# A change to a kernel

A Trainium2 kernel in Tile for eight cores. Each change is traced through the code before it is run; then its result is given, and at the end why.

## The kernel

This version passes the check below. Parts that the changes do not touch are left out, as marked.

~~~python
import concourse.tile as tile
from concourse import bass, mybir
from concourse.libnrt import ArmIdentity, fabric_of
AF = mybir.ActivationFunctionType
OP = mybir.AluOpType
ET = mybir.EngineType
BF = mybir.dt.bfloat16
I16 = mybir.dt.int16
F32 = mybir.dt.float32
F32R = mybir.dt.float32r
ALL = ("core_a", "core_b", "hbm")
NB, N, D, TAPS, PAD = 2, 512, 128, 17, 8
MASK_NEG, SINK_NEG = -9000000000000000.0, -1000000000.0
def input_shard_spec():
    return {"x": (ALL, None, None), "adj": (ALL, None, None)}
class Bank:
    def __init__(self, shape, dt, name):
        self.shape, self.dt, self.name = shape, dt, name
        self.users, self.ap, self.spare = 0, None, 0
class Step:
    def __init__(self, ways, reads, writes, bias, lag):
        self.tilt, self.hold, self.pick = 0, 0, -1
        self.ways, self.reads, self.writes, self.bias, self.lag = ways, reads, writes, bias, lag
        self.eng, self.cost, self.fn = ways[0]
        self.deps, self.succ = {}, []
        self.banks = [k for k in reads if isinstance(k, Bank)]
class Plan:
    LAT = {("PE", "PE"): 0, ("V", "V"): 127, ("A", "A"): 142, ("G", "G"): 98, ("G", "V"): 80, ("V", "G"): 190, ("V", "A"): 128,
           ("A", "V"): 152, ("A", "G"): 70, ("V", "PE"): 150}
    def __init__(self):
        self.steps, self.seen_w, self.seen_r, self.bias = [], {}, {}, 0
    def add(self, ways, reads=(), writes=(), lag=0):
        s = Step(ways, list(reads), list(writes), self.bias, lag)
        for k in s.reads:
            for w in self.seen_w.get(k, ()):
                s.deps[w] = True
        for k in s.writes:
            for r in self.seen_r.get(k, ()):
                s.deps[r] = True
            if isinstance(k, Bank):
                for w in self.seen_w.get(k, ()):
                    s.deps[w] = True
        for k in s.reads:
            self.seen_r.setdefault(k, []).append(s)
        for k in s.writes:
            if isinstance(k, Bank):
                self.seen_w[k] = [s]
                self.seen_r[k] = []
            else:
                self.seen_w.setdefault(k, []).append(s)
        for k in set(s.reads + s.writes):
            if isinstance(k, Bank):
                k.users += 1
        s.deps.pop(s, None)
        self.steps.append(s)
        return s
    def lat(self, a, b):
        return a.lag + self.LAT.get((a, b), 200 if a == "PE" else 170 if b == "PE" else 140)
# ... lines 59 to 135 left out
    def emit(self, order, alloc):
        for s, w, t, got in order:
            for k, i in got:
                k.ap = alloc(k, i)
            w[2]()
GH = "nmpT{}"
YH = "n{}"
GATE = (0, 0)
ONE_S = (1, 1)
ADD_M = (1, 1)
HALF = (1, 1)
FORM = "AA"
TILT = []
HOLD = []
PICK = []
GATHERS = [[(0, 4)], [(0, 2), (2, 4)]]
def kernel(tc, ins, outs):
    nc = tc.nc
    V, S, T, G = nc.vector, nc.scalar, nc.tensor, nc.gpsimd
    out = outs[0]
    PIECES = 3
    with tc.sbuf_pool(name="const", bufs=1) as cp, tc.psum_pool(name="banks", bufs=1) as pp:
        def const(shape, dt, name):
            return cp.tile(shape, dt, name=name)
        land = const([128, 8, NB, 512], BF, "land")
        with tc.collective(replica_groups=[list(range(8))], shared_outs=[land[:]], sems=PIECES) as cc, \
                tc.manual_schedule():
            body(tc, nc, V, S, T, G, ins, out, const, pp, land, cc)
def body(tc, nc, V, S, T, G, ins, out, const, pp, land, cc):
    idle = const([128, 512], BF, "idle")
    V.memset(idle[:], 0.0)
    ident = const([128, 128], BF, "ident")
    ones = const([128, 128], BF, "ones")
    V.memset(ones[:], 1.0)
    G.affine_select(out=ident[:], in_=ones[:], compare_op=OP.is_equal, fill=0.0, base=0,
                    pattern=[[-1, 128]], channel_multiplier=1)
# ... lines 172 to 182 left out
    WN = const([128, D], BF, "WN")
# ... lines 184 to 189 left out
    def tokens(src):
        return src.rearrange("(h p k) d -> p h k d", h=2, k=2)
    def tiles(dst):
        return dst.rearrange("p (h k) d -> p h k d", h=2)
    def row(q, t, i, name):
        q(out=t[i:i + 1, :], in_=ins["L0_gnn_" + name][None, :])
# ... lines 196 to 213 left out
    V.memset(nhalf[:], -0.5)
    warm = const([128, 4], F32, "warm")
    S.activation(warm[:], nhalf[:], AF.Exp)
    root = const([128, 2], BF, "root")
    V.memset(root[0:64], 0.07177734375 / 64)
    V.memset(root[64:128], ((4e-5 * D) ** 0.5 - 0.07177734375) / 64)
    sinkc = const([128, 1], F32, "sinkc")
    V.memset(sinkc[:], SINK_NEG)
    Wrep = const([128, 96], BF, "Wrep")
    V.memset(Wrep[:], 0.0)
    hpad = const([128, NB, 2, 266], BF, "hpad")
    V.memset(hpad[:, :, :, 0:4], 0.0)
    V.memset(hpad[:, :, :, 260:], 0.0)
    zS = [const([128, 4, 129], BF, f"zS{b}") for b in range(NB)]
    R = [const([96, 512], F32R, f"R{b}") for b in range(NB)]
    L = [const([96, 512], F32R, f"L{b}") for b in range(NB)]
    for b in range(NB):
        V.memset(zS[b][:, :, 128:129], 1.0)
        if not b:
            V.memset(R[b][32:64].bitcast(F32), -1.0)
            V.memset(L[b][0:32].bitcast(F32), -1.0)
    cen = const([128, 128], BF, "cen")
    cenm = const([128, 128], BF, "cenm")
    plan = Plan()
    def dcost(n, x=1.0):
        return 65 + n / 0.96 / x
    def acost(n, aps=0, sb=0):
        return (93 if sb else 51) + 0.833 * n + 93 * aps
    def dve(n, fn, r, w, x=1.0):
        plan.add([("V", dcost(n, x), fn)], r, w)
    def act(n, fn, r, w, aps=0, sb=0):
        plan.add([("A", acost(n, aps, sb), fn)], r, w)
    def pool(cost, fn, r, w, lag=0):
        plan.add([("G", cost, fn)], r, w, lag)
    def pe(n, fn, r, w):
        plan.add([("PE", 0.514 * n, fn)], r, w)
    def evac(n, dst, src, r, w, x=1.0):
        plan.add([("V", dcost(n, x), lambda: V.tensor_copy(dst, src())), ("A", acost(n), lambda: S.copy(dst, src()))], r, w)
    def either(n, fn, r, w, x=1.0):
        plan.add([("V", dcost(n, x), lambda: fn(V)), ("G", (2.2 if x > 1 else 2.4) * n + 30, lambda: fn(G))], r, w)
    def mm(bank, sub, lhsT, rhs, start, stop, n, r):
        pe(n, lambda: T.matmul(sub(bank.ap), lhsT=lhsT, rhs=rhs, start=start, stop=stop, skip_group_check=True),
           r, [bank])
    def load_vc():
        for k, (dst, src) in enumerate(((vC[0:3, :], ins["L0_gnn_b_ih"].rearrange("(g p) -> g p", p=128)),
                                        (vC[3:6, :], ins["L0_gnn_b_hh"].rearrange("(g p) -> g p", p=128)),
                                        (vC[6:7, :], ins["L1_gnn_wai"][:, :]), (vC[7:8, :], ins["L1_gnn_waj"][:, :]),
                                        (vC[8:9, :], ins["L1_gnn_bW"][None, :]), (bab[0:1, 0:1], ins["L1_gnn_bai"][None, :]),
                                        (bab[0:1, 1:2], ins["L1_gnn_baj"][None, :]))):
            pool(500, lambda dst=dst, src=src: G.dma_start(out=dst, in_=src), [], ["vC" if k < 5 else "bab"], 2000)
    def stay_warm():
        for k in range(4):
            p = Bank([128, 512], F32, f"warm{k}")
            p.spare = 2
            mm(p, whole, idle[:, 0:128], idle[:], True, True, 512, ["warm"])
    def warm_up():
        p = Bank([128, 512], F32, "warmps")
        for k in range(4):
            mm(p, whole, idle[:, 0:128], idle[:], True, True, 512, [])
    whole = lambda ap: ap[:]
    xT = [const([128, 512], BF, f"xT{b}") for b in range(NB)]
    msg = [const([128, 4, 128], BF, f"msg{b}") for b in range(NB)]
    wmT = const([128, 128], BF, "wmT")
    def tposes(bank, srcs, r, n=128, k=128):
        def go():
            for i, s in enumerate(srcs):
                T.transpose(bank.ap[:, i] if len(srcs) > 1 else bank.ap[:], s, ident[0:k, 0:k])
        pe(n * len(srcs), go, r, [bank])
    def x_front(b):
        p = Bank([128, 4, 128], BF, f"xTp{b}")
        tposes(p, [xN[:, b, j] for j in range(4)], [f"x{b}"])
        evac(512, xT[b][:], lambda: p.ap[:].rearrange("p j q -> p (j q)"), [p], [f"xT{b}"], 2)
    def wse_prep():
        p = Bank([128, 3], BF, "wsep")
        tposes(p, [wse[:]], ["wse"], 3, 3)
        dve(9, lambda: V.tensor_copy(Wrep[:].rearrange("c (k w) -> c k w", w=32)[:, :, 0:3],
                                     p.ap[:].unsqueeze(1).broadcast_to([128, 3, 3])), [p], ["Wrep"])
    def sim(b):
        p2 = Bank([96, 512], F32, f"SS{b}")
# ... lines 293 to 303 left out
    def wm_prep():
        p = Bank([128, 128], BF, "wmp")
        tposes(p, [wmN[:]], ["wm"])
        evac(128, wmT[:], lambda: p.ap[:], [p], ["wmT"], 2)
    bmb = const([128, 128], BF, "bmb")
    def bm_prep():
        p = Bank([128, 128], F32, "bmp")
        mm(p, whole, ones[:], bmrow[:], True, True, 128, ["bm"])
        evac(128, bmb[:], lambda: p.ap[:], [p], ["bmb"])
    def message(b):
        p = Bank([128, 4, 128], F32, f"msgp{b}")
        def go():
            if not ADD_M[b]:
                T.matmul(p.ap[:], lhsT=ones[:], rhs=bmrow[:].unsqueeze(1).broadcast_to([128, 4, 128]),
                         start=True, stop=False, skip_group_check=True)
            for j in range(4):
                T.matmul(p.ap[:, j], lhsT=xT[b][:, 128 * j:128 * j + 128], rhs=wmT[:], start=(ADD_M[b] and j == 0),
                         stop=(j == 3), skip_group_check=True)
# ... lines 322 to 326 left out
            plan.add([("V", dcost(512, 4), lambda: V.tensor_scalar(msg[b][:], pre[:], 0.0, None, OP.max)),
                      ("A", acost(512, 0, 1), lambda: S.activation(msg[b][:], pre[:], AF.Relu))], [f"pre{b}"], [f"msg{b}"])
# ... lines 329 to 331 left out
                      ("V", dcost(512), lambda: V.tensor_scalar(msg[b][:], p.ap[:], 0.0, None, OP.max))], [p], [f"msg{b}"])
# ... lines 333 to 339 left out
                def go(i=i, pa=pa, h=h):
                    for j in range(4):
                        T.transpose(pa.ap[:, i, j], adjN[:, b, j].rearrange("p (h q k) -> p h k q", h=2, k=2)[:, h, i],
                                    ident[:])
# ... lines 344 to 379 left out
        p1 = Bank([128, 128], BF, "w1p")
# ... lines 381 to 386 left out
            def go(p=pw, k0=k0, kn=kn):
                for k in range(kn):
                    T.matmul(p.ap[:, k], lhsT=c2v[:, k0 + k], rhs=dg2[:], start=(k == 0), stop=True,
                             skip_group_check=True)
# ... lines 391 to 396 left out
    PARTS = [[(0, 256), (256, 512)] if HALF[b] else [(0, 512)] for b in range(NB)]
    def conv(b):
# ... lines 399 to 413 left out
        ue, to = [const([128, 256], F32, f"{nm}{b}") for nm in ("ue", "to")]
# ... lines 415 to 424 left out
        plan.add([("V", dcost(256, 4) + 63, lambda: V.tensor_scalar(ck[:, 0], hp(ve[:]), bi[:, 1:2], 0.0, OP.add, OP.max)),
                  ("A", acost(256, 1, 1), lambda: S.activation(ck[:, 0], hp(ve[:]), AF.Relu, bias=bi[:, 1:2]))],
                 [f"ve{b}", "bi"], every)
        for t, (lo, hi) in enumerate(PARTS[b]):
            conv_part(b, t, lo // 2, hi // 2, mix, t2, vo, ck)
    def conv_part(b, t, lo, hi, mix, t2, vo, ck):
        n = hi - lo
        q = Bank([128, n], F32, f"cs{b}{t}")
        for a in range(9):
            lhsT, key = (wsum[:, a], "wsum") if a < 8 else (w2T[:, 16], "w2T4")
            mm(q, whole, lhsT, mix[:, a + lo:a + hi], a == 0, a == 8, n, [key, f"mix{b}"])
        dve(n + 64, lambda: V.scalar_tensor_tensor(vo[:, lo:hi], q.ap[:], bi[:, 1:2], t2[:, lo:hi], OP.add, OP.add),
            [q, "bi", f"t2{b}"], [f"vo{b}{t}"])
        dst = ck[:, 1, lo // 128:hi // 128]
        src = vo[:, lo:hi].rearrange("d (h p) -> d h p", p=128)
        plan.add([("V", dcost(n, 4), lambda: V.tensor_scalar(dst, src, 0.0, None, OP.max)),
                  ("A", acost(n, 0, 1), lambda: S.activation(dst, src, AF.Relu))], [f"vo{b}{t}"], [f"xcT{b}{t}"])
    wihT = const([128, 2, 3, 128], BF, "wihT")
    whhT = const([128, 3, 128], BF, "whhT")
    WT = const([128, 128], BF, "WT")
    vi = const([128, 1], BF, "vi")
    vj = const([128, 128], BF, "vj")
    vi8 = const([128, 1], BF, "vi8")
    vj8 = const([128, 128], BF, "vj8")
    vj2 = const([128, 128], BF, "vj2")
    C8 = const([128, 1], F32, "C8")
    bWb = const([128, 128], BF, "bWb")
    bWrep = const([128, 128], BF, "bWrep")
    Cc = const([128, 1], F32, "Cc")
    cab = const([128, 2], F32, "cab")
    brz0 = const([128, 2], F32, "brz0")
# ... lines 456 to 458 left out
    def gate_prep():
        for h in range(2):
            p = Bank([128, 3, 128], BF, f"wih{h}")
            tposes(p, [wihN[:, g, 128 * h:128 * h + 128] for g in range(3)], ["wih"])
            evac(384, wihT[:, h], lambda p=p: p.ap[:], [p], [f"wihT{h}"], 2)
        dve(128, lambda: V.tensor_scalar(whhN[:, 2], whhN[:, 2], 0.5, None, OP.mult), ["whh"], ["whhh"], 4)
        p2 = Bank([128, 3, 128], BF, "whhp")
        tposes(p2, [whhN[:, g] for g in range(3)], ["whh", "whhh"])
        evac(384, whhT[:], lambda: p2.ap[:], [p2], ["whhT"], 2)
        p3 = Bank([128, 9], BF, "vCp")
        tposes(p3, [vC[:]], ["vC"], 9, 9)
        dve(9, lambda: V.tensor_copy(cb[:], p3.ap[:]), [p3], ["cb"])
        dve(2, lambda: V.tensor_tensor(brz0[:], cb[:, 0:2], cb[:, 3:5], OP.add), ["cb"], ["brz0"])
        dve(2, lambda: V.tensor_scalar(brz[:], brz0[:], 0.5, None, OP.mult), ["brz0"], ["brz"])
        dve(2, lambda: V.tensor_scalar(bn[:, 1:2], cb[:, 5:6], 0.5, None, OP.mult), ["cb"], ["bn1"])
        dve(2, lambda: V.tensor_tensor(bn[:, 0:1], cb[:, 2:3], bn[:, 1:2], OP.add), ["cb", "bn1"], ["bn0"])
    def attn_prep():
        p = Bank([128, 128], F32, "WTp")
        mm(p, whole, WN[:], cen[:], True, True, 128, ["W", "cen"])
        evac(128, WT[:], lambda: p.ap[:], [p], ["WT"])
        p2 = Bank([128, 2], F32, "vvp")
        mm(p2, whole, WN[:], cb[:, 6:8], True, True, 10, ["W", "cb"])
        if "B" in FORM:
            dve(1, lambda: V.tensor_copy(vi[:], p2.ap[:, 0:1]), [p2], ["vi"])
            dve(128, lambda: V.tensor_copy(vj[:], p2.ap[:, 1:2].broadcast_to([128, 128])), [p2], ["vj"])
        if "A" in FORM:
            dve(1, lambda: V.tensor_scalar(vi8[:], p2.ap[:, 0:1], 0.8, None, OP.mult), [p2], ["vi8"])
            dve(128, lambda: V.tensor_scalar(vj8[:], p2.ap[:, 1:2].broadcast_to([128, 128]), 0.8, None, OP.mult), [p2], ["vj8"])
            dve(128, lambda: V.tensor_scalar(vj2[:], p2.ap[:, 1:2].broadcast_to([128, 128]), 0.2, None, OP.mult), [p2], ["vj2"])
        dve(128, lambda: V.tensor_copy(bWrep[:], cb[:, 8:9].broadcast_to([128, 128])), ["cb"], ["bWrep"])
        p3 = Bank([128, 136], F32, "bWp")
        def go():
            T.matmul(p3.ap[:, 0:128], lhsT=bWrep[:], rhs=cen[:], start=True, stop=True, skip_group_check=True)
            T.matmul(p3.ap[:, 128:130], lhsT=bWrep[:], rhs=cb[:, 6:8], start=False, stop=False, skip_group_check=True)
            T.matmul(p3.ap[:, 128:130], lhsT=ones[:], rhs=bab[:], start=False, stop=True, skip_group_check=True)
        pe(150, go, ["bWrep", "cb", "bab", "cen"], [p3])
        evac(128, bWb[:], lambda: p3.ap[:, 0:128], [p3], ["bWb"])
        dve(2, lambda: V.tensor_copy(cab[:], p3.ap[:, 128:130]), [p3], ["cab"])
        dve(1, lambda: V.tensor_tensor(Cc[:], cab[:, 0:1], cab[:, 1:2], OP.add), ["cab"], ["Cc"])
        if "A" in FORM:
            dve(1, lambda: V.tensor_scalar(C8[:], Cc[:], 0.8, None, OP.mult), ["Cc"], ["C8"])
    x1T = [const([128, 512], BF, f"x1T{b}") for b in range(NB)]
    x1 = [const([128, 4, 128], BF, f"x1{b}") for b in range(NB)]
    SQ = float(D) ** 0.5
    def gru(b):
        tiles_ = [const([128, 512], BF, f"{nm}{b}") for nm in ("tr", "tz", "q", "zm", "w", "n", "e", "x3")]
        if GATE[b]:
            x3 = tiles_[-1]
            plan.add([("V", dcost(512, 4), lambda: V.tensor_scalar(x3[:], xT[b][:], 3.0, None, OP.mult)),
                      ("G", 1452, lambda: G.tensor_scalar(x3[:], xT[b][:], 3.0, None, OP.mult))], [f"xT{b}"], [f"x3{b}"])
        for t, (lo, hi) in enumerate(PARTS[b]):
            gru_part(b, t, lo, hi, *tiles_)
    def gru_part(b, u, lo, hi, tr, tz, q, zm, w, n, e, x3):
        c, N_, B = slice(lo, hi), hi - lo, f"{b}{u}"
        for dst, name, g in ((tr, "r", 0), (tz, "z", 1)):
            p = Bank([128, N_], F32, f"{name}{B}")
            p.spare = 1
            mm(p, whole, wihT[:, 1, g], nmpT[b][:, c], True, False, N_, ["wihT1", f"nmpT{b}"])
            mm(p, whole, whhT[:, g], xT[b][:, c], False, False, N_, ["whhT", f"xT{b}"])
            mm(p, whole, wihT[:, 0, g], xcT[b][:, c], False, True, N_, ["wihT0", f"xcT{B}"])
            act(N_, lambda p=p, dst=dst, g=g: S.activation(dst[:, c], p.ap[:], AF.Tanh, scale=0.5, bias=brz[:, g:g + 1]),
                [p, "brz"], [f"t{name}{B}"], 1)
        pg = Bank([128, N_], F32, f"ghn{B}")
        pg.spare = 1
        mm(pg, whole, whhT[:, 2], xT[b][:, c], True, True, N_, ["whhT", f"xT{b}", GH.format(b)])
        dve(N_ + 64, lambda: V.scalar_tensor_tensor(q[:, c], pg.ap[:], bn[:, 1:2], tr[:, c], OP.add, OP.mult),
            [f"tr{B}", pg, "bn1"], [f"q{B}"])
        more = GATE[b]
        if not more:
            dve(N_, lambda: V.tensor_scalar(zm[:, c], tz[:, c], -1.0, None, OP.add), [f"tz{B}"], [f"zm{B}"], 4)
            dve(N_, lambda: V.scalar_tensor_tensor(w[:, c], tz[:, c], 3.0, xT[b][:, c], OP.add, OP.mult),
                [f"tz{B}", f"xT{b}"], [f"wx{B}"])
            terms = [(w, f"wx{B}", cen), (e, f"e{B}", cenm)]
        else:
            plan.add([("V", dcost(N_, 2), lambda: V.tensor_tensor(w[:, c], tz[:, c], xT[b][:, c], OP.mult)),
                      ("G", 1107 * N_ / 512, lambda: G.tensor_tensor(w[:, c], tz[:, c], xT[b][:, c], OP.mult))],
                     [f"tz{B}", f"xT{b}"], [f"wx{B}"])
            zm, terms = tz, [(x3, f"x3{b}", cen), (w, f"wx{B}", cen), (n, f"n{B}", cen), (e, f"e{B}", cenm)]
        pi = Bank([128, N_], F32, f"gin{B}")
        pi.spare = 1
        mm(pi, whole, wihT[:, 1, 2], nmpT[b][:, c], True, False, N_, ["wihT1", f"nmpT{b}", GH.format(b)])
        mm(pi, whole, whhT[:, 2], xT[b][:, c], False, False, N_, ["whhT", f"xT{b}"])
        mm(pi, whole, wihT[:, 0, 2], xcT[b][:, c], False, False, N_, ["wihT0", f"xcT{B}"])
        mm(pi, whole, ident[:], q[:, c], False, True, N_, [f"q{B}"])
        act(N_, lambda: S.activation(n[:, c], pi.ap[:], AF.Tanh, bias=bn[:, 0:1]), [pi, "bn0"], [f"n{B}"], 1)
        dve(N_, lambda: V.tensor_tensor(e[:, c], zm[:, c], n[:, c], OP.mult), [f"tz{B}" if more else f"zm{B}", f"n{B}"], [f"e{B}"], 2)
        for h in range(lo // 256, hi // 256):
            K = f"{b}{h}"
            py = Bank([128, 2, 129], F32, f"y{K}")
            for k, (src, key, wt) in enumerate(terms):
                def go(src=src, wt=wt, k=k, py=py, h=h):
                    for i in range(2):
                        c0 = 256 * h + 128 * i
                        T.matmul(py.ap[:, i, 0:128], lhsT=src[:, c0:c0 + 128], rhs=wt[:], start=(i == 0 and k == 0),
                                 stop=(k == len(terms) - 1), skip_group_check=True)
                    if not k:
                        T.matmul(py.ap[:, :, 128], lhsT=ones[:], rhs=root[:], start=False, stop=True,
                                 skip_group_check=True)
                pe(256 if k else 300, go, [key, "cen", "cenm", YH.format(B)] if k < len(terms) - 1 else [key], [py])
            ss, r = [const([128, 2], F32, f"{nm}{K}") for nm in ("ss", "rb")]
            for i in range(2):
                junk = const([128, 129], BF, f"junk{K}{i}")
                act(129, lambda i=i, junk=junk, ss=ss, py=py: S.activation(junk[:], py.ap[:, i], AF.Square, scale=1 / SQ,
                                                                          accum_out=ss[:, i:i + 1]), [py], [f"ss{K}"], 1)
            pool(664, lambda r=r, ss=ss: G.tensor_tensor(r[:], ss[:], nhalf[:, 0:2], OP.pow), [f"ss{K}"], [f"rb{K}"])
            dve(256, lambda h=h, r=r, py=py: V.tensor_tensor(
                x1[b][:, 2 * h:2 * h + 2], py.ap[:, :, 0:128], r[:].unsqueeze(2).broadcast_to([128, 2, 128]), OP.mult),
                [py, f"rb{K}"], [f"x1{K}"])
            pt = Bank([128, 2, 128], BF, f"x1Tp{K}")
            tposes(pt, [x1[b][:, 2 * h + i] for i in range(2)], [f"x1{K}"])
            evac(256, x1T[b][:, 256 * h:256 * h + 256], lambda pt=pt: pt.ap[:].rearrange("p a b -> p (a b)"), [pt],
                 [f"x1T{b}{h}"], 2)
    negm = [const([128, 4, N], BF, f"negm{b}") for b in range(NB)]
    yo = [land[:, 0, b].rearrange("p (j d) -> p j d", j=4) for b in range(NB)]
    def mask(b):
        for j in range(4):
            plan.add([("G", 1880, lambda j=j: G.tensor_scalar(negm[b][:, j], adjN[:, b, j], 0.0, MASK_NEG, OP.is_le, OP.mult)),
                      ("V", dcost(512, 4), lambda j=j: V.tensor_scalar(negm[b][:, j], adjN[:, b, j], 0.0, MASK_NEG,
                                                                       OP.is_le, OP.mult))], [f"adj{b}"], [f"ng{b}{j}"])
    def attn(b):
        form = FORM[b]
        vjx, vix, cx, kj, ki, kc = (vj, vi, Cc, "vj", "vi", "Cc") if form == "B" else (vj8, vi8, C8, "vj8", "vi8", "C8")
        X1T = [f"x1T{b}0", f"x1T{b}1"]
        def natural(sub, lhsT, r, start, stop):
            for h in range(2):
                mm(sub, lambda ap, h=h: ap[:, 256 * h:256 * h + 256], lhsT,
                   x1T[b][:, 256 * h:256 * h + 256].rearrange("d (k p) -> d p k", k=2), start and not h, stop, 256,
                   r + ([f"x1T{b}{h}"] if start else X1T))
        ajb = Bank([128, 512], F32, f"ajb{b}")
        natural(ajb, vjx[:], [kj], True, True)
        ajS = const([128, 512], BF, f"ajS{b}")
        if form == "A":
            evac(512, ajS[:], lambda: ajb.ap[:], [ajb], [f"ajS{b}"])
        pai = Bank([128, 4], F32, f"ai{b}")
        def go():
            for j in range(4):
                T.matmul(pai.ap[:, j:j + 1], lhsT=x1T[b][:, 128 * j:128 * j + 128], rhs=vix[:], start=(j == 0),
                         stop=(j == 3), skip_group_check=True)
        pe(200, go, [ki] + X1T, [pai])
        ai = const([128, 4], F32, f"aiS{b}")
        dve(66, lambda: V.tensor_scalar(ai[:], pai.ap[:], cx[:], None, OP.add), [pai, kc], [f"ai{b}"])
        for h in range(2):
            pz = Bank([128, 2, 128], F32, f"zz{b}{h}")
            def goz(pz=pz, h=h):
                for j in range(2):
                    c0 = 256 * h + 128 * j
                    T.matmul(pz.ap[:, j], lhsT=x1T[b][:, c0:c0 + 128], rhs=WT[:], start=(j == 0),
                             stop=(j == 1), skip_group_check=True)
            pe(256, goz, ["WT", f"x1T{b}{h}"], [pz])
            dve(256, lambda pz=pz, h=h: V.tensor_tensor(zS[b][:, 2 * h:2 * h + 2, 0:128], pz.ap[:],
                                                        bWb[:].unsqueeze(1).broadcast_to([128, 2, 128]), OP.add),
                [pz, "bWb"], [f"zS{b}"])
        for h in range(2):
            K = f"{b}{h}"
            mx, u, m0, M, b1, b2, sk, den, ss, rb = [
                const([128, 2], F32, f"{nm}{K}") for nm in
                ("mx", "u", "m0", "M", "b1", "b2", "sk", "den", "ssb", "rrb")]
            ws = [const([128, 512], F32, f"w{K}{i}") for i in range(2)]
            prs = [const([128, 512], BF, f"pr{K}{i}") for i in range(2)]
            a2 = ai[:, 2 * h:2 * h + 2]
            if form == "B":
                for i in range(2):
                    dve(530, lambda i=i, ws=ws, mx=mx, h=h: V.tensor_tensor_reduce(
                        ws[i][:], ajb.ap[:], negm[b][:, 2 * h + i], scale=1.0, scalar=-3e38, op0=OP.add, op1=OP.max,
                        accum_out=mx[:, i:i + 1]), [ajb, f"ng{b}{2 * h + i}"], [f"mx{K}", f"w{K}{i}"])
                dve(8, lambda u=u, mx=mx, a2=a2: V.tensor_tensor(u[:], mx[:], a2, OP.add), [f"mx{K}", f"ai{b}"], [f"u{K}"])
                dve(8, lambda u=u, m0=m0: V.scalar_tensor_tensor(m0[:], u[:], 0.2, u[:], OP.mult, OP.max), [f"u{K}"], [f"m0{K}"])
                dve(8, lambda M=M, m0=m0: V.tensor_scalar(M[:], m0[:], SINK_NEG, None, OP.max), [f"m0{K}"], [f"M{K}"])
                dve(8, lambda b1=b1, a2=a2, M=M: V.tensor_tensor(b1[:], a2, M[:], OP.subtract), [f"M{K}", f"ai{b}"], [f"b1{K}"])
                dve(8, lambda b2=b2, a2=a2, M=M: V.scalar_tensor_tensor(b2[:], a2, 0.2, M[:], OP.mult, OP.subtract),
                    [f"M{K}", f"ai{b}"], [f"b2{K}"])
                act(2, lambda sk=sk, M=M: S.activation(sk[:], M[:], AF.Exp, bias=sinkc[:], scale=-1.0), [f"M{K}"], [f"sk{K}"])
                for i in range(2):
                    p1, p2 = [const([128, 512], BF, f"{nm}{K}{i}") for nm in ("p1", "p2")]
                    act(512, lambda p1=p1, w=ws[i], b1=b1, i=i: S.activation(p1[:], w[:], AF.Exp, bias=b1[:, i:i + 1]),
                        [f"w{K}{i}", f"b1{K}"], [f"p1{K}{i}"], 1, 1)
                    act(512, lambda p2=p2, w=ws[i], b2=b2, i=i: S.activation(p2[:], w[:], AF.Exp, bias=b2[:, i:i + 1], scale=0.2),
                        [f"w{K}{i}", f"b2{K}"], [f"p2{K}{i}"], 1, 1)
                    plan.add([("V", dcost(512, 2), lambda p1=p1, p2=p2, pr=prs[i]: V.tensor_tensor(pr[:], p1[:], p2[:], OP.max)),
                              ("G", 1107, lambda p1=p1, p2=p2, pr=prs[i]: G.tensor_tensor(
                                  pr[:].bitcast(I16), p1[:].bitcast(I16), p2[:].bitcast(I16), OP.max))],
                             [f"p1{K}{i}", f"p2{K}{i}"], [f"pr{K}{i}"])
            else:
                for i in range(2):
                    j = 2 * h + i
                    rl = const([128, 512], BF, f"rl{K}{i}")
                    plan.add([("V", dcost(512, 4) + 63, lambda rl=rl, j=j: V.tensor_scalar(rl[:], ajS[:], ai[:, j:j + 1], 0.0, OP.add, OP.max)),
                              ("A", acost(512, 1, 1), lambda rl=rl, j=j: S.activation(rl[:], ajS[:], AF.Relu, bias=ai[:, j:j + 1])),
                              ("G", 1961, lambda rl=rl, j=j: G.tensor_scalar(rl[:], ajS[:], ai[:, j:j + 1], 0.0, OP.add, OP.max))],
                             [f"ajS{b}", f"ai{b}"], [f"rl{K}{i}"])
                    pm = Bank([128, 512], F32, f"pm{K}{i}")
                    pm.spare = 1
                    mm(pm, whole, ident[:], negm[b][:, j], True, False, 512, [f"ng{b}{j}"] + X1T)
                    natural(pm, vj2[:], ["vj2"], False, True)
                    dve(524, lambda i=i, ws=ws, mx=mx, rl=rl, pm=pm: V.tensor_tensor_reduce(
                        ws[i][:], rl[:], pm.ap[:], scale=-1.0, scalar=-SINK_NEG, op0=OP.add, op1=OP.min,
                        accum_out=mx[:, i:i + 1]), [f"rl{K}{i}", pm], [f"mx{K}{i}", f"w{K}{i}"])
                    act(512, lambda i=i, ws=ws, mx=mx, pr=prs[i]: S.activation(pr[:], ws[i][:], AF.Exp, scale=-1.0,
                                                                               bias=mx[:, i:i + 1]),
                        [f"w{K}{i}", f"mx{K}{i}"], [f"pr{K}{i}"], 1, 1)
                act(2, lambda sk=sk, mx=mx: S.activation(sk[:], mx[:], AF.Exp, bias=sinkc[:]), [f"mx{K}0", f"mx{K}1"], [f"sk{K}"], 1, 1)
            po = Bank([128, 2, 129], F32, f"po{K}")
            pt = Bank([128, 2, 4, 128], BF, f"pt{K}")
            y = const([128, 2, 129], F32, f"y2{K}")
            for i in range(2):
                def gop(pr=prs[i], pt=pt, i=i):
                    for jm in range(4):
                        T.transpose(pt.ap[:, i, jm], pr[:].rearrange("p (h q k) -> p h k q", h=2, k=2)[:, jm // 2, jm % 2], ident[:])
                pe(512, gop, [f"pr{K}{i}"], [pt])
                pT = const([128, 4, 128], BF, f"pT{K}{i}")
                evac(512, pT[:], lambda pt=pt, i=i: pt.ap[:, i], [pt], [f"pT{K}{i}"], 2)
                def gov(pT=pT, po=po, i=i):
                    for jm in range(4):
                        T.matmul(po.ap[:, i], lhsT=pT[:, jm], rhs=zS[b][:, jm], start=(i == 0 and jm == 0),
                                 stop=(jm == 3), skip_group_check=True)
                pe(516, gov, [f"pT{K}{i}", f"zS{b}"], [po])
            dve(8, lambda den=den, po=po, sk=sk: V.tensor_tensor(den[:], po.ap[:, :, 128], sk[:], OP.add),
                [po, f"sk{K}"], [f"den{K}"])
            dve(8, lambda den=den, y=y: V.tensor_scalar(y[:, :, 128], den[:], (1e-5 * D) ** 0.5, None, OP.mult),
                [f"den{K}"], [f"dd{K}"])
            for i in range(2):
                j = 2 * h + i
                dve(190, lambda y=y, i=i, j=j, po=po, den=den: V.scalar_tensor_tensor(
                    y[:, i, 0:128], x1[b][:, j], den[:, i:i + 1], po.ap[:, i, 0:128], OP.mult, OP.add),
                    [po, f"den{K}", f"x1{K}"], [f"y2{K}{i}"])
                junk = const([128, 129], F32, f"junkb{K}{i}")
                plan.add([("A", acost(129, 1, 1), lambda y=y, i=i, ss=ss, junk=junk: S.activation(
                               junk[:], y[:, i], AF.Square, scale=1 / SQ, accum_out=ss[:, i:i + 1])),
                          ("V", dcost(137), lambda y=y, i=i, ss=ss, junk=junk: V.tensor_tensor_reduce(
                               junk[:], y[:, i], y[:, i], scale=1.0 / D, scalar=0.0, op0=OP.mult, op1=OP.add,
                               accum_out=ss[:, i:i + 1]))], [f"y2{K}{i}", f"dd{K}"], [f"ss2{K}"])
            pool(664, lambda ss=ss, rb=rb: G.tensor_tensor(rb[:], ss[:], nhalf[:, 0:2], OP.pow), [f"ss2{K}"], [f"rrb{K}"])
            plan.add([(e, c, lambda y=y, rb=rb, h=h, o=o: o.tensor_tensor(
                yo[b][:, 2 * h:2 * h + 2], y[:, :, 0:128], rb[:].unsqueeze(2).broadcast_to([128, 2, 128]), OP.mult))
                for e, c, o in (("V", 337, V), ("G", 640, G))], [f"rrb{K}", f"y2{K}0", f"y2{K}1"], [f"yo{K}"])
        for n, (lo, hi) in enumerate(GATHERS[b]):
            pool(400, lambda n=n, lo=lo, hi=hi: gather(b, lo, hi, n + sum(len(g) for g in GATHERS[:b])),
                 [f"yo{b}{h}" for h in range(2) if lo <= 2 * h < hi], [f"sent{b}{n}"], 2500)
            plan.add([("Q", 728 * (hi - lo), lambda: None)], [f"sent{b}{n}"], [f"stored{b}{n}"])
    def gather(b, lo, hi, piece):
        src = yo[b][:, lo:hi].rearrange("p j d -> p (j d)")
        lnd = land[:, :, b, D * lo:D * hi]
        dst = out.rearrange("(r b) (h p k) d -> b h p r (k d)", b=NB, h=2, k=2)[b]
        fab = fabric_of("TRN2")
        everyone = [ArmIdentity(k, n=128) for k in range(128)]
        by_logical = {a.logical: a for a in everyone}
        sem = cc.sems[piece]
        for arm in tc.SwitchCoreId(engines=[ET.Pool, ET.SP], n=128):
            rank = arm.logical % 8
            base = arm.logical - rank
            r0 = by_logical[base].pa
            mask = lambda a: fab.get_dma_mask(a.pa.rid, int(a.pa.se_id), r0.rid, int(r0.se_id))
            if rank:
                cc.remote_dma(lnd[:, rank], src, remote_sem=sem, pid=r0.pnc,
                              routing_id=r0.rid, dma_engine_mask=mask(arm))
            else:
                inc = sum(bin(mask(by_logical[base + r])).count("1") for r in range(1, 8))
                cc.wait_entry_barrier(synchronizes=[])
                cc.wait_inc(sem, inc, acquire=[lnd[:, 1:]])
                for h in range(lo // 2, hi // 2):
                    nc.sync.dma_start(out=dst[h], in_=land[:, :, b, 256 * h:256 * h + 256])
    warm_up()
    plan.bias = -20000
# ... lines 722 to 725 left out
    plan.bias = 30000
# ... lines 727 to 737 left out
        plan.bias = 30000 * (1 - b)
# ... lines 739 to 743 left out
        plan.bias = 0 * (1 - b)
        mask(b)
        attn(b)
    plan.bias = -90000
# ... lines 748 to 752 left out
    plan.arrv, plan.efv = arrivals, engine_free
    best = plan.order(arrivals, engine_free)
    plan.emit(best[1], lambda k, i: pp.tile(k.shape, k.dt, name=k.name, tag=f"bank{i}"))
    return best
~~~

## The check

Each version is built for the chip and then run in the instruction-level simulator with its race detector on. The run must end, and the outputs must be finite and agree with the reference within bounds. A version can fail by a data race, a semaphore race, a deadlock, NaN or inf, wrong values, a read of memory that it has not written, or a refusal by the build. The simulator fills memory that was never written with NaN and refuses most reads of bytes that still belong to an earlier tile. Tile gives a tile its slot at its first write; tiles of one tag take their slots in the order in which the code first writes them, while other ready work may be reordered; a deadlock over slots is found when the kernel is built. The race detector takes semaphore waits and drains, with what follows from them, as order. Queue order serves between TensorE's matmuls and transposes, except in the row-tile case below; on another engine it does not order a compute instruction's write after an earlier compute instruction's read, whatever the distance. It also counts as data races, when nothing orders them, two engines on one PSUM bank and 32-partition quadrant, reads included; two matmuls from different row tiles of one tiling mode into one bank and quadrant; and two Pool instructions in which different Q7 cores both read or both write the same 16 partitions, the cores being counted from each operand's start partition. A wait on an engine's compute instruction covers its earlier compute instructions. Most reads of SBUF or PSUM bytes last written under another tensor's name are refused, padding included.

## Change 1, to the kernel above

~~~diff
--- before.py
+++ after.py
@@ -26,7 +26,7 @@
         self.banks = [k for k in reads if isinstance(k, Bank)]
 class Plan:
     LAT = {("PE", "PE"): 0, ("V", "V"): 127, ("A", "A"): 142, ("G", "G"): 98, ("G", "V"): 80, ("V", "G"): 190, ("V", "A"): 128,
-           ("A", "V"): 152, ("A", "G"): 70, ("V", "PE"): 150}
+           ("A", "V"): 152, ("A", "G"): 70, ("V", "PE"): 150, ("A", "PE"): 155}
     def __init__(self):
         self.steps, self.seen_w, self.seen_r, self.bias = [], {}, {}, 0
     def add(self, ways, reads=(), writes=(), lag=0):
@@ -144,7 +144,6 @@
 ONE_S = (1, 1)
 ADD_M = (1, 1)
 HALF = (1, 1)
-FORM = "AA"
 TILT = []
 HOLD = []
 PICK = []
@@ -214,21 +213,23 @@
     V.memset(nhalf[:], -0.5)
     warm = const([128, 4], F32, "warm")
     S.activation(warm[:], nhalf[:], AF.Exp)
+    share = const([128, 128], BF, "share")
+    V.memset(share[:], 1.0 / 128)
     root = const([128, 2], BF, "root")
     V.memset(root[0:64], 0.07177734375 / 64)
     V.memset(root[64:128], ((4e-5 * D) ** 0.5 - 0.07177734375) / 64)
-    sinkc = const([128, 1], F32, "sinkc")
-    V.memset(sinkc[:], SINK_NEG)
     Wrep = const([128, 96], BF, "Wrep")
     V.memset(Wrep[:], 0.0)
     hpad = const([128, NB, 2, 266], BF, "hpad")
     V.memset(hpad[:, :, :, 0:4], 0.0)
     V.memset(hpad[:, :, :, 260:], 0.0)
     zS = [const([128, 4, 129], BF, f"zS{b}") for b in range(NB)]
+    wide = [const([128, 4, N + 1], F32, f"wd{b}") for b in range(NB)]
     R = [const([96, 512], F32R, f"R{b}") for b in range(NB)]
     L = [const([96, 512], F32R, f"L{b}") for b in range(NB)]
     for b in range(NB):
         V.memset(zS[b][:, :, 128:129], 1.0)
+        V.memset(wide[b][:, :, 512:513], -SINK_NEG)
         if not b:
             V.memset(R[b][32:64].bitcast(F32), -1.0)
             V.memset(L[b][0:32].bitcast(F32), -1.0)
@@ -442,8 +443,6 @@
     wihT = const([128, 2, 3, 128], BF, "wihT")
     whhT = const([128, 3, 128], BF, "whhT")
     WT = const([128, 128], BF, "WT")
-    vi = const([128, 1], BF, "vi")
-    vj = const([128, 128], BF, "vj")
     vi8 = const([128, 1], BF, "vi8")
     vj8 = const([128, 128], BF, "vj8")
     vj2 = const([128, 128], BF, "vj2")
@@ -478,13 +477,9 @@
         evac(128, WT[:], lambda: p.ap[:], [p], ["WT"])
         p2 = Bank([128, 2], F32, "vvp")
         mm(p2, whole, WN[:], cb[:, 6:8], True, True, 10, ["W", "cb"])
-        if "B" in FORM:
-            dve(1, lambda: V.tensor_copy(vi[:], p2.ap[:, 0:1]), [p2], ["vi"])
-            dve(128, lambda: V.tensor_copy(vj[:], p2.ap[:, 1:2].broadcast_to([128, 128])), [p2], ["vj"])
-        if "A" in FORM:
-            dve(1, lambda: V.tensor_scalar(vi8[:], p2.ap[:, 0:1], 0.8, None, OP.mult), [p2], ["vi8"])
-            dve(128, lambda: V.tensor_scalar(vj8[:], p2.ap[:, 1:2].broadcast_to([128, 128]), 0.8, None, OP.mult), [p2], ["vj8"])
-            dve(128, lambda: V.tensor_scalar(vj2[:], p2.ap[:, 1:2].broadcast_to([128, 128]), 0.2, None, OP.mult), [p2], ["vj2"])
+        dve(1, lambda: V.tensor_scalar(vi8[:], p2.ap[:, 0:1], 0.8, None, OP.mult), [p2], ["vi8"])
+        dve(128, lambda: V.tensor_scalar(vj8[:], p2.ap[:, 1:2].broadcast_to([128, 128]), 0.8, None, OP.mult), [p2], ["vj8"])
+        dve(128, lambda: V.tensor_scalar(vj2[:], p2.ap[:, 1:2].broadcast_to([128, 128]), 0.2, None, OP.mult), [p2], ["vj2"])
         dve(128, lambda: V.tensor_copy(bWrep[:], cb[:, 8:9].broadcast_to([128, 128])), ["cb"], ["bWrep"])
         p3 = Bank([128, 136], F32, "bWp")
         def go():
@@ -495,20 +490,18 @@
         evac(128, bWb[:], lambda: p3.ap[:, 0:128], [p3], ["bWb"])
         dve(2, lambda: V.tensor_copy(cab[:], p3.ap[:, 128:130]), [p3], ["cab"])
         dve(1, lambda: V.tensor_tensor(Cc[:], cab[:, 0:1], cab[:, 1:2], OP.add), ["cab"], ["Cc"])
-        if "A" in FORM:
-            dve(1, lambda: V.tensor_scalar(C8[:], Cc[:], 0.8, None, OP.mult), ["Cc"], ["C8"])
+        dve(1, lambda: V.tensor_scalar(C8[:], Cc[:], 0.8, None, OP.mult), ["Cc"], ["C8"])
     x1T = [const([128, 512], BF, f"x1T{b}") for b in range(NB)]
     x1 = [const([128, 4, 128], BF, f"x1{b}") for b in range(NB)]
     SQ = float(D) ** 0.5
     def gru(b):
-        tiles_ = [const([128, 512], BF, f"{nm}{b}") for nm in ("tr", "tz", "q", "zm", "w", "n", "e", "x3")]
-        if GATE[b]:
-            x3 = tiles_[-1]
-            plan.add([("V", dcost(512, 4), lambda: V.tensor_scalar(x3[:], xT[b][:], 3.0, None, OP.mult)),
-                      ("G", 1452, lambda: G.tensor_scalar(x3[:], xT[b][:], 3.0, None, OP.mult))], [f"xT{b}"], [f"x3{b}"])
+        tiles_ = [const([128, 512], BF, f"{nm}{b}") for nm in ("tr", "tz", "q", "zm", "w", "n", "e", "wq", "x3")]
+        x3 = tiles_[-1]
+        plan.add([("V", dcost(512, 4), lambda: V.tensor_scalar(x3[:], xT[b][:], 3.0, None, OP.mult)),
+                  ("G", 1452, lambda: G.tensor_scalar(x3[:], xT[b][:], 3.0, None, OP.mult))], [f"xT{b}"], [f"x3{b}"])
         for t, (lo, hi) in enumerate(PARTS[b]):
             gru_part(b, t, lo, hi, *tiles_)
-    def gru_part(b, u, lo, hi, tr, tz, q, zm, w, n, e, x3):
+    def gru_part(b, u, lo, hi, tr, tz, q, zm, w, n, e, w0, x3):
         c, N_, B = slice(lo, hi), hi - lo, f"{b}{u}"
         for dst, name, g in ((tr, "r", 0), (tz, "z", 1)):
             p = Bank([128, N_], F32, f"{name}{B}")
@@ -526,8 +519,11 @@
         more = GATE[b]
         if not more:
             dve(N_, lambda: V.tensor_scalar(zm[:, c], tz[:, c], -1.0, None, OP.add), [f"tz{B}"], [f"zm{B}"], 4)
-            dve(N_, lambda: V.scalar_tensor_tensor(w[:, c], tz[:, c], 3.0, xT[b][:, c], OP.add, OP.mult),
-                [f"tz{B}", f"xT{b}"], [f"wx{B}"])
+            def wpool():
+                G.tensor_tensor(w0[:, c], tz[:, c], xT[b][:, c], OP.mult)
+                G.tensor_tensor(w[:, c], w0[:, c], x3[:, c], OP.add)
+            plan.add([("V", dcost(N_ + 64), lambda: V.scalar_tensor_tensor(w[:, c], tz[:, c], 3.0, xT[b][:, c], OP.add, OP.mult)),
+                      ("G", 4.4 * N_ + 100, wpool)], [f"tz{B}", f"xT{b}", f"x3{b}"], [f"wx{B}"])
             terms = [(w, f"wx{B}", cen), (e, f"e{B}", cenm)]
         else:
             plan.add([("V", dcost(N_, 2), lambda: V.tensor_tensor(w[:, c], tz[:, c], xT[b][:, c], OP.mult)),
@@ -541,7 +537,7 @@
         mm(pi, whole, wihT[:, 0, 2], xcT[b][:, c], False, False, N_, ["wihT0", f"xcT{B}"])
         mm(pi, whole, ident[:], q[:, c], False, True, N_, [f"q{B}"])
         act(N_, lambda: S.activation(n[:, c], pi.ap[:], AF.Tanh, bias=bn[:, 0:1]), [pi, "bn0"], [f"n{B}"], 1)
-        dve(N_, lambda: V.tensor_tensor(e[:, c], zm[:, c], n[:, c], OP.mult), [f"tz{B}" if more else f"zm{B}", f"n{B}"], [f"e{B}"], 2)
+        either(N_, lambda o: o.tensor_tensor(e[:, c], zm[:, c], n[:, c], OP.mult), [f"tz{B}" if more else f"zm{B}", f"n{B}"], [f"e{B}"], 2)
         for h in range(lo // 256, hi // 256):
             K = f"{b}{h}"
             py = Bank([128, 2, 129], F32, f"y{K}")
@@ -561,9 +557,12 @@
                 act(129, lambda i=i, junk=junk, ss=ss, py=py: S.activation(junk[:], py.ap[:, i], AF.Square, scale=1 / SQ,
                                                                           accum_out=ss[:, i:i + 1]), [py], [f"ss{K}"], 1)
             pool(664, lambda r=r, ss=ss: G.tensor_tensor(r[:], ss[:], nhalf[:, 0:2], OP.pow), [f"ss{K}"], [f"rb{K}"])
-            dve(256, lambda h=h, r=r, py=py: V.tensor_tensor(
-                x1[b][:, 2 * h:2 * h + 2], py.ap[:, :, 0:128], r[:].unsqueeze(2).broadcast_to([128, 2, 128]), OP.mult),
-                [py, f"rb{K}"], [f"x1{K}"])
+            def onact(h=h, r=r, py=py):
+                for i in range(2):
+                    S.activation(x1[b][:, 2 * h + i], py.ap[:, i, 0:128], AF.Copy, scale=r[:, i:i + 1])
+            plan.add([("V", dcost(256), lambda h=h, r=r, py=py: V.tensor_tensor(
+                          x1[b][:, 2 * h:2 * h + 2], py.ap[:, :, 0:128], r[:].unsqueeze(2).broadcast_to([128, 2, 128]), OP.mult)),
+                      ("A", 2 * acost(128, 1), onact)], [py, f"rb{K}"], [f"x1{K}"])
             pt = Bank([128, 2, 128], BF, f"x1Tp{K}")
             tposes(pt, [x1[b][:, 2 * h + i] for i in range(2)], [f"x1{K}"])
             evac(256, x1T[b][:, 256 * h:256 * h + 256], lambda pt=pt: pt.ap[:].rearrange("p a b -> p (a b)"), [pt],
@@ -576,8 +575,7 @@
                       ("V", dcost(512, 4), lambda j=j: V.tensor_scalar(negm[b][:, j], adjN[:, b, j], 0.0, MASK_NEG,
                                                                        OP.is_le, OP.mult))], [f"adj{b}"], [f"ng{b}{j}"])
     def attn(b):
-        form = FORM[b]
-        vjx, vix, cx, kj, ki, kc = (vj, vi, Cc, "vj", "vi", "Cc") if form == "B" else (vj8, vi8, C8, "vj8", "vi8", "C8")
+        vjx, vix, cx, kj, ki, kc = vj8, vi8, C8, "vj8", "vi8", "C8"
         X1T = [f"x1T{b}0", f"x1T{b}1"]
         def natural(sub, lhsT, r, start, stop):
             for h in range(2):
@@ -587,8 +585,7 @@
         ajb = Bank([128, 512], F32, f"ajb{b}")
         natural(ajb, vjx[:], [kj], True, True)
         ajS = const([128, 512], BF, f"ajS{b}")
-        if form == "A":
-            evac(512, ajS[:], lambda: ajb.ap[:], [ajb], [f"ajS{b}"])
+        evac(512, ajS[:], lambda: ajb.ap[:], [ajb], [f"ajS{b}"])
         pai = Bank([128, 4], F32, f"ai{b}")
         def go():
             for j in range(4):
@@ -604,66 +601,38 @@
                     c0 = 256 * h + 128 * j
                     T.matmul(pz.ap[:, j], lhsT=x1T[b][:, c0:c0 + 128], rhs=WT[:], start=(j == 0),
                              stop=(j == 1), skip_group_check=True)
-            pe(256, goz, ["WT", f"x1T{b}{h}"], [pz])
-            dve(256, lambda pz=pz, h=h: V.tensor_tensor(zS[b][:, 2 * h:2 * h + 2, 0:128], pz.ap[:],
-                                                        bWb[:].unsqueeze(1).broadcast_to([128, 2, 128]), OP.add),
-                [pz, "bWb"], [f"zS{b}"])
+                T.matmul(pz.ap[:], lhsT=share[:], rhs=bWb[:].unsqueeze(1).broadcast_to([128, 2, 128]), start=False,
+                         stop=True, skip_group_check=True)
+            pe(512, goz, ["WT", "bWb", f"x1T{b}{h}"], [pz])
+            evac(256, zS[b][:, 2 * h:2 * h + 2, 0:128], lambda pz=pz: pz.ap[:], [pz], [f"zS{b}"])
         for h in range(2):
             K = f"{b}{h}"
-            mx, u, m0, M, b1, b2, sk, den, ss, rb = [
-                const([128, 2], F32, f"{nm}{K}") for nm in
-                ("mx", "u", "m0", "M", "b1", "b2", "sk", "den", "ssb", "rrb")]
-            ws = [const([128, 512], F32, f"w{K}{i}") for i in range(2)]
-            prs = [const([128, 512], BF, f"pr{K}{i}") for i in range(2)]
-            a2 = ai[:, 2 * h:2 * h + 2]
-            if form == "B":
-                for i in range(2):
-                    dve(530, lambda i=i, ws=ws, mx=mx, h=h: V.tensor_tensor_reduce(
-                        ws[i][:], ajb.ap[:], negm[b][:, 2 * h + i], scale=1.0, scalar=-3e38, op0=OP.add, op1=OP.max,
-                        accum_out=mx[:, i:i + 1]), [ajb, f"ng{b}{2 * h + i}"], [f"mx{K}", f"w{K}{i}"])
-                dve(8, lambda u=u, mx=mx, a2=a2: V.tensor_tensor(u[:], mx[:], a2, OP.add), [f"mx{K}", f"ai{b}"], [f"u{K}"])
-                dve(8, lambda u=u, m0=m0: V.scalar_tensor_tensor(m0[:], u[:], 0.2, u[:], OP.mult, OP.max), [f"u{K}"], [f"m0{K}"])
-                dve(8, lambda M=M, m0=m0: V.tensor_scalar(M[:], m0[:], SINK_NEG, None, OP.max), [f"m0{K}"], [f"M{K}"])
-                dve(8, lambda b1=b1, a2=a2, M=M: V.tensor_tensor(b1[:], a2, M[:], OP.subtract), [f"M{K}", f"ai{b}"], [f"b1{K}"])
-                dve(8, lambda b2=b2, a2=a2, M=M: V.scalar_tensor_tensor(b2[:], a2, 0.2, M[:], OP.mult, OP.subtract),
-                    [f"M{K}", f"ai{b}"], [f"b2{K}"])
-                act(2, lambda sk=sk, M=M: S.activation(sk[:], M[:], AF.Exp, bias=sinkc[:], scale=-1.0), [f"M{K}"], [f"sk{K}"])
-                for i in range(2):
-                    p1, p2 = [const([128, 512], BF, f"{nm}{K}{i}") for nm in ("p1", "p2")]
-                    act(512, lambda p1=p1, w=ws[i], b1=b1, i=i: S.activation(p1[:], w[:], AF.Exp, bias=b1[:, i:i + 1]),
-                        [f"w{K}{i}", f"b1{K}"], [f"p1{K}{i}"], 1, 1)
-                    act(512, lambda p2=p2, w=ws[i], b2=b2, i=i: S.activation(p2[:], w[:], AF.Exp, bias=b2[:, i:i + 1], scale=0.2),
-                        [f"w{K}{i}", f"b2{K}"], [f"p2{K}{i}"], 1, 1)
-                    plan.add([("V", dcost(512, 2), lambda p1=p1, p2=p2, pr=prs[i]: V.tensor_tensor(pr[:], p1[:], p2[:], OP.max)),
-                              ("G", 1107, lambda p1=p1, p2=p2, pr=prs[i]: G.tensor_tensor(
-                                  pr[:].bitcast(I16), p1[:].bitcast(I16), p2[:].bitcast(I16), OP.max))],
-                             [f"p1{K}{i}", f"p2{K}{i}"], [f"pr{K}{i}"])
-            else:
-                for i in range(2):
-                    j = 2 * h + i
-                    rl = const([128, 512], BF, f"rl{K}{i}")
-                    plan.add([("V", dcost(512, 4) + 63, lambda rl=rl, j=j: V.tensor_scalar(rl[:], ajS[:], ai[:, j:j + 1], 0.0, OP.add, OP.max)),
-                              ("A", acost(512, 1, 1), lambda rl=rl, j=j: S.activation(rl[:], ajS[:], AF.Relu, bias=ai[:, j:j + 1])),
-                              ("G", 1961, lambda rl=rl, j=j: G.tensor_scalar(rl[:], ajS[:], ai[:, j:j + 1], 0.0, OP.add, OP.max))],
-                             [f"ajS{b}", f"ai{b}"], [f"rl{K}{i}"])
-                    pm = Bank([128, 512], F32, f"pm{K}{i}")
-                    pm.spare = 1
-                    mm(pm, whole, ident[:], negm[b][:, j], True, False, 512, [f"ng{b}{j}"] + X1T)
-                    natural(pm, vj2[:], ["vj2"], False, True)
-                    dve(524, lambda i=i, ws=ws, mx=mx, rl=rl, pm=pm: V.tensor_tensor_reduce(
-                        ws[i][:], rl[:], pm.ap[:], scale=-1.0, scalar=-SINK_NEG, op0=OP.add, op1=OP.min,
-                        accum_out=mx[:, i:i + 1]), [f"rl{K}{i}", pm], [f"mx{K}{i}", f"w{K}{i}"])
-                    act(512, lambda i=i, ws=ws, mx=mx, pr=prs[i]: S.activation(pr[:], ws[i][:], AF.Exp, scale=-1.0,
-                                                                               bias=mx[:, i:i + 1]),
-                        [f"w{K}{i}", f"mx{K}{i}"], [f"pr{K}{i}"], 1, 1)
-                act(2, lambda sk=sk, mx=mx: S.activation(sk[:], mx[:], AF.Exp, bias=sinkc[:]), [f"mx{K}0", f"mx{K}1"], [f"sk{K}"], 1, 1)
+            mx, den, ss, rb = [const([128, 2], F32, f"{nm}{K}") for nm in ("mx", "den", "ssb", "rrb")]
+            ws, sk = wide[b][:, 2 * h:2 * h + 2], const([128, 2, 514], BF, f"pr{K}")
+            for i in range(2):
+                j = 2 * h + i
+                rl = const([128, 512], BF, f"rl{K}{i}")
+                plan.add([("V", dcost(512, 4) + 63, lambda rl=rl, j=j: V.tensor_scalar(rl[:], ajS[:], ai[:, j:j + 1], 0.0, OP.add, OP.max)),
+                          ("A", acost(512, 1, 1), lambda rl=rl, j=j: S.activation(rl[:], ajS[:], AF.Relu, bias=ai[:, j:j + 1])),
+                          ("G", 1961, lambda rl=rl, j=j: G.tensor_scalar(rl[:], ajS[:], ai[:, j:j + 1], 0.0, OP.add, OP.max))],
+                         [f"ajS{b}", f"ai{b}"], [f"rl{K}{i}"])
+                pm = Bank([128, 512], F32, f"pm{K}{i}")
+                pm.spare = 1
+                mm(pm, whole, ident[:], negm[b][:, j], True, False, 512, [f"ng{b}{j}"] + X1T)
+                natural(pm, vj2[:], ["vj2"], False, True)
+                dve(524, lambda i=i, ws=ws, mx=mx, rl=rl, pm=pm: V.tensor_tensor_reduce(
+                    ws[:, i, 0:512], rl[:], pm.ap[:], scale=-1.0, scalar=-SINK_NEG, op0=OP.add, op1=OP.min,
+                    accum_out=mx[:, i:i + 1]), [f"rl{K}{i}", pm], [f"mx{K}{i}", f"w{K}{i}"])
+                act(512, lambda i=i, ws=ws, mx=mx, sk=sk: S.activation(sk[:, i, 0:513], ws[:, i], AF.Exp, scale=-1.0,
+                                                                           bias=mx[:, i:i + 1]),
+                    [f"w{K}{i}", f"mx{K}{i}"], [f"pr{K}{i}"], 1, 1)
             po = Bank([128, 2, 129], F32, f"po{K}")
             pt = Bank([128, 2, 4, 128], BF, f"pt{K}")
             y = const([128, 2, 129], F32, f"y2{K}")
             for i in range(2):
-                def gop(pr=prs[i], pt=pt, i=i):
+                def gop(pr=sk[:, i, 0:512], pt=pt, i=i):
                     for jm in range(4):
-                        T.transpose(pt.ap[:, i, jm], pr[:].rearrange("p (h q k) -> p h k q", h=2, k=2)[:, jm // 2, jm % 2], ident[:])
+                        T.transpose(pt.ap[:, i, jm], pr.rearrange("p (h q k) -> p h k q", h=2, k=2)[:, jm // 2, jm % 2], ident[:])
                 pe(512, gop, [f"pr{K}{i}"], [pt])
                 pT = const([128, 4, 128], BF, f"pT{K}{i}")
                 evac(512, pT[:], lambda pt=pt, i=i: pt.ap[:, i], [pt], [f"pT{K}{i}"], 2)
@@ -672,8 +641,8 @@
                         T.matmul(po.ap[:, i], lhsT=pT[:, jm], rhs=zS[b][:, jm], start=(i == 0 and jm == 0),
                                  stop=(jm == 3), skip_group_check=True)
                 pe(516, gov, [f"pT{K}{i}", f"zS{b}"], [po])
-            dve(8, lambda den=den, po=po, sk=sk: V.tensor_tensor(den[:], po.ap[:, :, 128], sk[:], OP.add),
-                [po, f"sk{K}"], [f"den{K}"])
+            dve(8, lambda den=den, po=po, sk=sk: V.tensor_tensor(den[:], po.ap[:, :, 128], sk[:, :, 512], OP.add),
+                [po, f"pr{K}0", f"pr{K}1"], [f"den{K}"])
             dve(8, lambda den=den, y=y: V.tensor_scalar(y[:, :, 128], den[:], (1e-5 * D) ** 0.5, None, OP.mult),
                 [f"den{K}"], [f"dd{K}"])
             for i in range(2):
@@ -688,9 +657,13 @@
                                junk[:], y[:, i], y[:, i], scale=1.0 / D, scalar=0.0, op0=OP.mult, op1=OP.add,
                                accum_out=ss[:, i:i + 1]))], [f"y2{K}{i}", f"dd{K}"], [f"ss2{K}"])
             pool(664, lambda ss=ss, rb=rb: G.tensor_tensor(rb[:], ss[:], nhalf[:, 0:2], OP.pow), [f"ss2{K}"], [f"rrb{K}"])
+            def yact(y=y, rb=rb, h=h):
+                for i in range(2):
+                    S.activation(yo[b][:, 2 * h + i], y[:, i, 0:128], AF.Copy, scale=rb[:, i:i + 1])
             plan.add([(e, c, lambda y=y, rb=rb, h=h, o=o: o.tensor_tensor(
                 yo[b][:, 2 * h:2 * h + 2], y[:, :, 0:128], rb[:].unsqueeze(2).broadcast_to([128, 2, 128]), OP.mult))
-                for e, c, o in (("V", 337, V), ("G", 640, G))], [f"rrb{K}", f"y2{K}0", f"y2{K}1"], [f"yo{K}"])
+                for e, c, o in (("V", 337, V), ("G", 570, G))] + [("A", 2 * acost(128, 1, 1), yact)],
+                [f"rrb{K}", f"y2{K}0", f"y2{K}1"], [f"yo{K}"])
         for n, (lo, hi) in enumerate(GATHERS[b]):
             pool(400, lambda n=n, lo=lo, hi=hi: gather(b, lo, hi, n + sum(len(g) for g in GATHERS[:b])),
                  [f"yo{b}{h}" for h in range(2) if lo <= 2 * h < hi], [f"sent{b}{n}"], 2500)
~~~

### Trace

1. Hunks in order. (a) `LAT` gains `("A", "PE"): 155`, a planning number. (b) `FORM` is removed. (c) New `share` [128,128] BF of 1/128; `sinkc` is removed. (d) New `wide[b]` [128,4,513] F32, with column 512 set to `-SINK_NEG`. (e) `vi`, `vj` and the form branches go. (f) `gru` makes `x3` in every case and adds tile `wq`; `gru_part` takes `w0`. (g) `wx` may run on Pool as two instructions. (h) `e` may run on Pool. (i) `x1` may run on ScalarE with a pointer scale. (j) The bias add of `pz` moves to TensorE, and its evacuation becomes `evac`. (k) `ws`/`prs`/`sk` become slices of `wide` and one `pr{K}` tile of [128,2,514] BF; the separate sink exponential goes. (l) `den` reads `sk[:, :, 512]`. (m) `yo` may be written by ScalarE.

2. Removed names. Does a printed line still use `FORM`, `vi`, `vj`, `sinkc`, `prs` or `a2`? `attn_prep` and `attn` held the printed uses, and every one is rewritten: `vjx, vix, cx ... = vj8, vi8, C8`, with `vi8`, `vj8`, `vj2`, `C8` now made unconditionally. `Cc` is still written for `C8`. The left-out lines cannot be inspected for these names. No printed use dangles.

3. `LAT`. `lat` only does `self.LAT.get((a, b), ...)`, so it changes estimated times and perhaps order, while dependencies come from `deps`. The body of `order` is left out; the verdict does not lean on it.

4. `share` on TensorE. Trip j=0: `pz.ap[:, 0]`, `start=True`, clears the written-bits of the bank and writes columns 0..127. Trip j=1: `start=False`, columns 128..255, bits clear, so it overwrites and sets them. Then `T.matmul(pz.ap[:], lhsT=share[:], rhs=bWb...broadcast, start=False)` covers columns 0..255, all bits set, so it adds. The Trainium skill, on the PSUM page, states exactly this: add where the bit is set, overwrite where clear, with `last_mm` having no effect on hardware, so with `skip_group_check=True` on these matmuls the earlier `stop=(j == 1)` does no harm.

5. Value of that matmul. Output [p,d] = sum over k of (1/128)·bWb[k,d]. Are the rows of `bWb` equal? It comes from `lhsT=bWrep` (each row k holds one value across all columns) times `cen`, so every output partition is the same. The sum of 128 equal bf16 values over 128 is the value itself; 1/128 is exact in bf16. Shapes: the moving operand is 256 columns, output 256 F32 = 1 KiB, within one bank. Operands start at partition 0 with K=128, so there is one row tile.

6. Order for `bWb` and `share`. `pe(512, goz, ["WT", "bWb", f"x1T{b}{h}"], [pz])` adds the key, so emission puts the `evac` of `bWb` earlier; the old addition read the same key at the same point of the plan. `share` is memset before any step is emitted, as a tracked tile, and Tile supplies the semaphore to TensorE.

7. `evac(256, zS[b][:, 2*h:2*h+2, 0:128], lambda pz=pz: pz.ap[:], ...)`. Destination [128,2,128], source [128,2,128]. On ScalarE it is a PSUM to SBUF copy, legal. Column 128 still holds the memset 1.0. `gov` keeps the key `zS{b}`, with both writers in `seen_w`.

8. `wide`. h=0 takes rows 0..1, h=1 rows 2..3. The reduce writes `ws[:, i, 0:512]` from `rl` and `pm` of 512 each. ScalarE reads `ws[:, i]`, 513 elements. Who writes element 512? `V.memset(wide[b][:, :, 512:513], -SINK_NEG)` covers all four rows of each b, before the plan. No unwritten byte is read there, and the tile's name does not change.

9. Sink value. Output element 512 = exp(-1·1e9 + mx). The old line was exp(mx + sinkc) with sinkc = -1e9: equal. If all are masked, mx = 1e9 by the seed `scalar=-SINK_NEG`, giving 1; otherwise practically 0. Both are exact in bf16. Masked entries have w near 9e15, exp gives 0. No overflow, since mx is the minimum and includes the seed.

10. `pr{K}` layout. Row length 1028 BF elements. ScalarE writes `sk[:, i, 0:513]`; i=1 starts at byte 1028, element-aligned. Columns 513 stay unwritten: does anything read them? `gop` reads `sk[:, i, 0:512]`, rearranged to q=128 with step 2; `den` reads `sk[:, :, 512]`, [128,2]. Neither touches 513.

11. `den`. Inputs: PSUM F32 [128,2] and SBUF BF [128,2], one PSUM tensor input, legal on VectorE. Keys `pr{K}0`, `pr{K}1` replace `sk{K}`, so both exponentials are emitted first.

12. `gru` unpacking. Names: tr, tz, q, zm, w, n, e, wq, x3, nine; the parameter list tr, tz, q, zm, w, n, e, w0, x3, nine. `x3 = tiles_[-1]` agrees. `wx` reads `x3{b}`, so x3 precedes it. No closed-over name of `wpool` is rebound in the GATE=0 branch, and `c` belongs to one call.

13. `wpool`. w0 = tz·x, then w = w0 + 3x = (tz+3)·x, as on VectorE. Extra bf16 roundings of w0 and x3 are about 2^-9 relative, the size of the rounding of w itself. The second Pool instruction reads what the first wrote: all operands start at partition 0, so each core reads its own 16 partitions, and Tile tracks the read after the write. The two halves u write disjoint columns.

14. `e` by `either`: zm, n, e are SBUF BF, so Pool may touch them. PSUM is not involved. The call `either(N_, fn, r, w, 2)` fits its signature.

15. `onact`. Reads `py.ap[:, i, 0:128]` in PSUM, scale `r[:, i:i+1]` F32 [128,1], writes BF SBUF. Is a pointer scale allowed with Copy? The Trainium skill's ScalarE page gives ACTIVATE a scale as an immediate or per-partition pointer, and Copy sits in every table set; the builder's own treatment of Copy is not printed. The step depends on `rb{K}`, hence after both Square reads, and only one engine reads the bank then.

16. `yact`. Writes `yo[b][:, 2*h + i]`, slot 0 of `land`, 128 columns per i: h=1, i=1 gives j=3. Scale `rb`, SBUF. The gather step reads `yo{b}{h}`, and Tile must wait on ScalarE instead of VectorE or Pool for `src`. `lnd[:, 1:]`, filled remotely, is disjoint from slot 0. Defaults capture y, rb, h.

17. Space. `wide` 16,416 against the old `ws` 16,384; `pr` 8,224 against 8,192; `wq` 2,048; `share` 256; about two dozen small tiles vanish. Growth is near 1–2 KiB; the total cannot be formed.

18. Weighing. No step leads to a failure. The riskiest new access is the ScalarE read of element 512 of `wide`, closed by the memset over all four rows; next is Copy with a pointer scale, which the ACTIVATE form supports. What remains is the unseen planner choosing a changed order. The forecast is a pass.

Verdict before the run: it passes the check (chance of passing: 86 in 100).

### Result

The version passed the check.

## Why change 1 passed

A near version deadlocked:

~~~text
concourse.bass_interp.DeadlockException: Deadlock detected!
Tile w0_244 (needed by I-614, InstTensorScalarPtr from kernel.py::530) is waiting for a slot of tag 'w0' (without tag= or offset=, a tile's tag is its name) of pool 'const' (bufs=1); all of that tag's slots are held by w0_166.
If the tiles on a line above must be live at the same time, raise bufs= for their tag or give some of them another tag.
Core 0, ins I-626, InstTensorScalarPtr from kernel.py::526 deadlocked waiting for instruction I-614, InstTensorScalarPtr from kernel.py::530 to start in instruction I-626
[cut]
~~~

From that version to this one:

~~~diff
--- before.py
+++ after.py
@@ -145,5 +145,4 @@
 ADD_M = (1, 1)
 HALF = (1, 1)
-FORM = "AA"
 TILT = []
 HOLD = []
@@ -220,6 +219,4 @@
     V.memset(root[0:64], 0.07177734375 / 64)
     V.memset(root[64:128], ((4e-5 * D) ** 0.5 - 0.07177734375) / 64)
-    sinkc = const([128, 1], F32, "sinkc")
-    V.memset(sinkc[:], SINK_NEG)
     Wrep = const([128, 96], BF, "Wrep")
     V.memset(Wrep[:], 0.0)
@@ -228,5 +225,5 @@
     V.memset(hpad[:, :, :, 260:], 0.0)
     zS = [const([128, 4, 129], BF, f"zS{b}") for b in range(NB)]
-    wide = [const([128, 4, N + 1], F32, f"w{b}") for b in range(NB)]
+    wide = [const([128, 4, N + 1], F32, f"wd{b}") for b in range(NB)]
     R = [const([96, 512], F32R, f"R{b}") for b in range(NB)]
     L = [const([96, 512], F32R, f"L{b}") for b in range(NB)]
@@ -447,6 +444,4 @@
     whhT = const([128, 3, 128], BF, "whhT")
     WT = const([128, 128], BF, "WT")
-    vi = const([128, 1], BF, "vi")
-    vj = const([128, 128], BF, "vj")
     vi8 = const([128, 1], BF, "vi8")
     vj8 = const([128, 128], BF, "vj8")
@@ -501,5 +496,5 @@
     SQ = float(D) ** 0.5
     def gru(b):
-        tiles_ = [const([128, 512], BF, f"{nm}{b}") for nm in ("tr", "tz", "q", "zm", "w", "n", "e", "w0", "x3")]
+        tiles_ = [const([128, 512], BF, f"{nm}{b}") for nm in ("tr", "tz", "q", "zm", "w", "n", "e", "wq", "x3")]
         x3 = tiles_[-1]
         plan.add([("V", dcost(512, 4), lambda: V.tensor_scalar(x3[:], xT[b][:], 3.0, None, OP.mult)),
~~~

The place most easily broken is the naming of the new tiles in pool `const`, which has `bufs=1`. A tile without a tag takes its name as its tag, as the message says, so two live tiles of one name compete for one slot.

In the near version `wide` was named `f"w{b}"` and the `gru` list held both `"w"` and `"w0"`. For b=0, "w"+"0" gives `w0`, the same name as `wide[0]`. `wide[0]` is first written by its memset of column 512 and is read much later, in `attn`, so it keeps the slot. The `gru` tile `w0` cannot get it, and the build stops: `w0_244` waits on `w0_166`. By the hunk headers, line 530 of the near version is the VectorE write of `w` for `wx` (line 525 here), so `w0_244` is the `gru` tile. The holder `w0_166` is then the other printed tile of that name, `wide[0]`.

In this version `f"wd{b}"` gives `wd0`, `wd1`, and `"wq"` gives `wq0`, `wq1`. Neither meets `w0`, `w1` of `gru`, nor the old `w{K}{i}` names, which are gone. The nine list names with b appended, and `pr{K}`, `share`, are distinct from the other printed names. The left-out lines' names are not visible, but the build passed.

On a chip. No chip run of this version is shown, and a pass in the simulator leaves that open.

The trace in hindsight. The forecast was right, but no step tested the real risk. Step 8 says of `wide` "the tile's name does not change" and never compares `wd0` with the other names; step 12 checks the list's order and count, not the tags that `"w"` and `"wq"` make. The deciding fact, one name one slot at `bufs=1`, appears in no step.

Step 17's "about two dozen small tiles vanish" holds as a count of `tile()` calls: of the ten small names per `K`, `u`, `m0`, `M`, `b1`, `b2`, `sk` go, 6 × 4 = 24, and `sinkc`, `vi` and `vj` go too. Its growth of "near 1–2 KiB" holds. With `FORM = "AA"` the tiles `u`, `m0`, `M`, `b1`, `b2`, `vi` and `vj` were never written. With `GATE = (0, 0)` `x3` was not written before and is now. Step 17's 16,416 and 8,224 recount correctly. Steps 2, 3 and 18 left open what the left-out lines and the unseen planner do; step 15's doubt about Copy is settled only if that way was chosen, which is not printed.

To carry over. When a change adds tiles to a `bufs=1` pool whose tags default to names, expand every formatted name with its real indices and compare it with the names of all tiles still live.
